# A change to a kernel

A Trainium2 kernel in raw Bass. Each change is traced through the code before it is run; then its result is given, and at the end why.

## The inputs

From the reference program:

~~~python
kernel_name = 'mk_prb_d4_jaxref_r8_775e81'
~~~

The reference program's inputs, by name, type and shape:

~~~text
L0_attn_inputs: float32 [16, 256, 128]
L0_attn_W_in: float32 [128, 512]
L0_attn_K_conv: float32 [4, 1, 256]
L0_attn_b_conv: float32 [256]
L0_attn_W_x: float32 [128, 96]
L0_attn_W_dt: float32 [64, 256]
L0_attn_b_dt: float32 [256]
L0_attn_A_log: float32 [256, 16]
L0_attn_D: float32 [256]
L0_attn_W_out: float32 [256, 128]
L0_attn_b_out: float32 [128]
L0_ffn_norm_weight: float32 [128]
L0_ffn_router_weight: float32 [16, 128]
L0_ffn_router_bias: float32 [16]
L0_ffn_fc1_weight: float32 [12, 512, 128]
L0_ffn_fc1_bias: float32 [12, 512]
L0_ffn_fc2_weight: float32 [12, 128, 512]
L0_ffn_fc2_bias: float32 [12, 128]
L0_ffn_constant_vectors: float32 [2, 128]
L1_attn_Wq: float32 [128, 128]
L1_attn_bq: float32 [128]
L1_attn_Wk: float32 [128, 128]
L1_attn_bk: float32 [128]
L1_attn_Wv: float32 [128, 128]
L1_attn_bv: float32 [128]
L1_attn_Wo: float32 [128, 128]
L1_attn_bo: float32 [128]
L1_ffn_w1: float32 [8, 352, 128]
L1_ffn_w2: float32 [8, 128, 352]
L1_ffn_w3: float32 [8, 352, 128]
L1_ffn_new_w1: float32 [1, 352, 128]
L1_ffn_new_w2: float32 [1, 128, 352]
L1_ffn_new_w3: float32 [1, 352, 128]
L1_ffn_gate_weight: float32 [8, 128]
L1_ffn_new_gate_weight: float32 [1, 128]
L1_ffn_gate_bias: float32 [1]
L2_attn_w_qkv: float32 [128, 384]
L2_attn_b_qkv: float32 [384]
L2_attn_a_q: float32 [8, 16]
L2_attn_b_q: float32 [16, 8]
L2_attn_a_v: float32 [8, 16]
L2_attn_b_v: float32 [16, 8]
L2_attn_w_proj: float32 [128, 128]
L2_attn_b_proj: float32 [128]
L2_ffn_ln_g: float32 [128]
L2_ffn_ln_b: float32 [128]
L2_ffn_attn_w: float32 [128, 128]
L2_ffn_attn_b: float32 [128]
L2_ffn_gate_w: float32 [128, 8]
L2_ffn_w1: float32 [8, 128, 512]
L2_ffn_b1: float32 [8, 512]
L2_ffn_w2: float32 [8, 512, 128]
L2_ffn_b2: float32 [8, 128]
L2_ffn_next_w: float32 [128, 128]
L2_ffn_next_b: float32 [128]
L3_attn_ln_g: float32 [128]
L3_attn_ln_b: float32 [128]
L3_attn_W_in: float32 [128, 640]
L3_attn_b_in: float32 [640]
L3_attn_W_out: float32 [256, 128]
L3_attn_b_out: float32 [128]
L3_attn_gamma_q: float32 [128]
L3_attn_beta_q: float32 [128]
L3_attn_gamma_k: float32 [128]
L3_attn_beta_k: float32 [128]
L3_ffn_wg: float32 [128, 8]
L3_ffn_w1: float32 [8, 128, 512]
L3_ffn_b1: float32 [8, 512]
L3_ffn_w2: float32 [8, 512, 128]
L3_ffn_b2: float32 [8, 128]
~~~

## The kernel

This version passes the check below. Parts that the changes do not touch are left out, as marked.

~~~python
from collections import namedtuple
from contextlib import ExitStack, contextmanager
import concourse.bass as bass
from concourse import mybir
F32 = mybir.dt.float32
BF16 = mybir.dt.bfloat16
I32 = mybir.dt.int32
ALU = mybir.AluOpType
ACT = mybir.ActivationFunctionType
AX_X = mybir.AxisListType.X
P = 128
D = 128
BATCH, T = 16, 256
N = BATCH * T
NT = N // P
QT = T // P
HEADS = 16
# ... lines 18 to 20 left out
ROW, ID, WEIGHT, BLANKS = D + 2, D, D + 1, 4
TAKEN = -1e30
EXP_CENTRE = 2e-6
DI, DS, DTR, TAPS = 256, 16, 64, 4
DC = DI // P
E0, CAP0, F0, FIRST_MLP0 = 16, 512, 512, 4
# ... lines 27 to 32 stand in the diff
FC = F0 // P
class Names:
# ... lines 35 to 47 left out
def section(nc, title, *names):
    sems = [nc.alloc_semaphore(f"{title}_{n}") for n in names]
    with ExitStack() as ctx:
        def sb(name, shape, dt=F32):
            return ctx.enter_context(nc.sbuf_tensor(f"{title}_{name}", shape, dt))
# ... lines 53 to 81 left out
def mark_rows(nc, g, marked, k, w):
    nc.gpsimd.iota(g.xn_row[:, :, ID].bitcast(I32), pattern=[[P, NT]], base=k * N, channel_multiplier=1,
                   allow_small_or_imprecise_dtypes=True).then_inc(marked, 1)
    nc.gpsimd.tensor_copy(g.xn_row[:, :, WEIGHT], w).then_inc(marked, 1)
def normalise(nc, g, title, src, dst, dst_t, scale_col=None, bias_col=None, pool_job=None,
              router=None, n_exp=0, disp=None, arriving=(), router_scale=None, prefetch=None, second=None, raw=False,
              table=None, beside=None):
    G = 4
    LB = 7
    RAW_ROOTS = 2
    with section(nc, title, "cols_in", "stats_done", "aggr_done", "var_ready", "std_ready", "rstd_step", "xn_ready",
# ... lines 93 to 115 left out
        with nc.Block() as block:
# ... lines 117 to 247 left out
            def _(act):
# ... lines 249 to 262 left out
                for b in range(NT // G):
# ... lines 264 to 267 left out
                    to = dst_t[:, b * G * P:(b + 1) * G * P]
# ... lines 269 to 301 left out
def mamba_front(nc, g, t, u, gate_d, delta, bc_d, r, disp, ybuf, scattered, f):
    SHIFTS = ((1, 0), (0, -1), (2, 1), (3, 2))
    AT_COUNT, AT_SIGMOID = 3, 3
    CH = 512
    NCH = N // CH
# ... lines 307 to 317 stand in the diff
        b_dt = s.sb("b_dt", [P, DC])
        dtx = s.sb("dtx", [P, 2, CH])
        bc = s.sb("bc", [W, 2, CH])
        with ExitStack() as early:
            job = routing(nc, g, s, lambda name, shape, dt=F32: early.enter_context(
                nc.sbuf_tensor(f"route0_{name}", shape, dt)), t, "route0", E0, 2, CAP0, FIRST_MLP0, r, banks=(4, 5),
                scale=r.r2[:])
        e = s.sb("e", [P, DC, N])
# ... lines 326 to 336 left out
        with nc.Block() as block:
            @block.sync
            def _(sp):
# ... lines 340 to 345 left out
                for k in range(2):
                    sp.dma_start(ybuf[k * N:(k + 1) * N, :].rearrange("(t p) d -> p t d", p=P),
                                 g.xn[:]).then_inc(s.rows_set, 16)
                def store_rows(ch):
                    sp.wait_ge(s.bc_done, ch + 1)
# ... lines 351 to 356 left out
                for ch in range(BESIDE, NCH):
                    store_rows(ch)
                for p in range(2):
                    sp.wait_ge(gate_out[p], BATCH // 2 * 16)
                    sp.wait_ge(bc_out[p], NCH // 2 * 16)
                sp.wait_ge(s.rows_set, 32)
            @block.gpsimd
            def _(pool):
                job.gpsimd(pool)
# ... lines 366 to 379 stand in the diff
                    x = g.xn_t[:, cols(ch)]
                    if ch == 0:
                        pe.wait_ge(s.delta_in, 64)
                    elif ch == BESIDE + 1:
                        pe.wait_ge(s.act_done, BATCH)
                    else:
                        pe.wait_ge(s.dtx_done, before(ch) + 1)
                        pe.wait_ge(s.bc_done, before(ch) + 1)
                    nc.tensor.matmul(g.ps[:, dt_bank(ch), :], w_dt_in[:], x, start=True, stop=True)
                    nc.tensor.matmul(g.ps[0:W, bc_bank(ch), :], w_bc[:], x, start=True,
                                     stop=True).then_inc(s.dt_ready, 1)
                def steps(ch):
                    pe.wait_ge(s.dtx_done, ch + 1)
                    if ch == 0:
                        pe.wait_ge(s.r_done, 1)
                    elif ch != BESIDE + 1:
                        pe.wait_ge(s.zb_done, before(ch) + 1)
# ... lines 397 to 472 left out
            def _(dve):
                def take(ch):
                    dve.wait_ge(s.dt_ready, ch + 1)
                    if ch >= 2:
                        dve.wait_ge(s.z_ready, ch - 1)
                        dve.wait_ge(bc_out[ch % 2], ch // 2 * 16)
                    nc.vector.tensor_copy(dtx[:, ch % 2], g.ps[:, dt_bank(ch), :]).then_inc(s.dtx_done, 1)
                    nc.vector.tensor_copy(bc[:, ch % 2], g.ps[0:W, bc_bank(ch), :]).then_inc(s.bc_done, 1)
                def give(ch):
                    dve.wait_ge(s.z_ready, ch + 1)
# ... lines 483 to 485 left out
                    ins.then_inc(s.zb_done, 1)
                def finish(ch):
                    dve.wait_ge(s.ln_done, ch + 1)
# ... lines 489 to 510 stand in the diff
                take(BESIDE)
                take(BESIDE + 1)
# ... lines 513 to 518 left out
                for ch in range(2, NCH - 1):
# ... lines 520 to 523 left out
def mamba_scan(nc, g, t, u, gate_d, delta, bc_d, disp, ybuf, r, scattered, f):
# ... lines 525 to 528 left out
    DA, E0_BANK, BO, E1_BANK = 0, 4, 5, 7
    Y_BANK = (3, 6)
    PIECES = TT // P
    RING, HELD, AHEAD, HELD_X = 3, 4, 6, 4
    NE, CT = E0 - FIRST_MLP0, CAP0 // P
    W2, B1, B2, WN = FC * P, 2 * FC * P, 2 * FC * P + FC, 2 * FC * P + FC + D
    FIRST, SPACING = NT - SCATTERED_IN_FRONT + 3, 6
    TURN, UP0, UP1, DOWN0, DOWN1 = 0, 2, 4, 6, 7
    A_TURN, A_UP0, A_UP1 = 2, 4, 6
    GRP, SLOTS = 4, 4
    NGRP = NT // GRP
    RESULT = DOWN1 + 5
    Q_LOAD = FIRST + SPACING * (NE - 1) + RESULT + 4
    Q_WEIGH, EACH = Q_LOAD + 2, 3
    JOINED = NB - 2
    names = [f"rows_in{j}" for j in range(NGRP)]
    with section(nc, "scan", *names, "skip_made", "zeroed", "du_ready", "bu_made",
                 "da_ready", "scan_done", "hc_ready", "sum_done", "yg_ready", "o_ready", "o_taken",
                 "gate_in", "b_in0", "b_in1", "b_in2", "b_in3", "c_in0", "c_in1", "c_in2", "c_in3", "ew_in0", "ew_in1", "ex_in0", "ex_in1", "ex_in2", "ex_in3", "turned", "xt_ready", "h_ready",
                 "act_done", "y_ready", "y_out", "stored", "weighted", "joined", "x_taken") as s:
        a_neg, d_col, w_out = f.a_neg, f.d_col, f.w_out
        d_diag = s.sb("d_diag", [P, DC, P])
        exp_centre = s.sb("exp_centre", [P, 1])
        du = s.sb("du", [P, 2, DC, TT])
        b_rows = s.sb("b_rows", [P, HELD, TT])
# ... lines 554 to 556 left out
        gate = s.sb("gate", [P, DC, TT])
        ew = s.sb("ew", [P, 2, WN])
# ... lines 559 to 565 stand in the diff
        rows_in = s.sems[:NGRP]
        join_bank = (E0_BANK, E1_BANK)
        ew_in, ex_in = (s.ew_in0, s.ew_in1), (s.ex_in0, s.ex_in1, s.ex_in2, s.ex_in3)
        b_in, c_in = (s.b_in0, s.b_in1, s.b_in2, s.b_in3), (s.c_in0, s.c_in1, s.c_in2, s.c_in3)
        def span(b):
            return slice(b * TT, (b + 1) * TT)
# ... lines 572 to 575 left out
        def phase(q, offset):
            e, rest = divmod(q - FIRST - offset, SPACING)
            return e if rest == 0 and 0 <= e < NE else None
        def weighted_at(q):
            j, rest = divmod(q - Q_WEIGH, EACH)
# ... lines 581 to 584 left out
        with nc.Block() as block:
            @block.sync
            def _(sp):
# ... lines 588 to 591 left out
                def load_b(q):
# ... lines 593 to 597 left out
                    sp.dma_start(b_rows[:, q % HELD], bc_d[:, n, span(b)].to_broadcast([P, TT])).then_inc(b_in[q % HELD], 16)
                def load_c(q):
                    if q >= NQ:
                        return
                    b, n = divmod(q, DS)
                    if q >= HELD:
                        sp.wait_ge(s.hc_ready, (q - HELD + 1) * DC)
                    sp.dma_start(c_rows[:, q % HELD], bc_d[:, DS + n, span(b)].to_broadcast([P, TT])
                                 ).then_inc(c_in[q % HELD], 16)
                def load_weights(e):
                    if e >= 2:
                        sp.wait_ge(s.y_out, e - 1)
                    sp.dma_start(ew[:, e % 2], t["f0_packed"][e]).then_inc(ew_in[e % 2], 16)
                def load_tokens(e):
                    if e >= HELD_X:
                        sp.wait_ge(s.stored, (e - HELD_X + 1) * CT * 16)
                    sp.dma_start(exin[:, e % HELD_X], disp[e * CAP0:(e + 1) * CAP0, :].rearrange("(t p) d -> p t d", p=P)
                                 ).then_inc(ex_in[e % HELD_X], 16)
                def load_rows(j):
                    if j >= SLOTS:
                        sp.wait_ge(s.joined, j - SLOTS + 1)
                    for k in range(2):
                        at = k * N + j * GRP * P
                        sp.dma_start(gb[:, j % SLOTS, k], ybuf[at:at + GRP * P, :].rearrange("(t p) d -> p t d", p=P)
                                     ).then_inc(rows_in[j], 16)
# ... lines 623 to 628 left out
                for q in range(NQ):
                    b, n = divmod(q, DS)
                    load_b(q + HELD)
                    load_c(q + HELD)
                    if q == FIRST - 2:
                        sp.wait_ge(scattered, 2 * NT * 16)
                        for e in range(HELD_X):
                            load_tokens(e)
                    e = phase(q, DOWN1 + 2)
                    if e is not None and e + 2 < NE:
                        load_weights(e + 2)
                    e = phase(q, RESULT + 4)
                    if e is not None and e + HELD_X < NE:
                        load_tokens(e + HELD_X)
                    if q == Q_LOAD:
                        sp.wait_ge(s.stored, NE * CT * 16)
                        for j in range(SLOTS):
                            load_rows(j)
                    j = joined_at(q - 1)
                    if j is not None and j + SLOTS < NGRP:
                        load_rows(j + SLOTS)
# ... lines 650 to 652 left out
            def _(pool):
# ... lines 654 to 656 left out
                                            ALU.mult).then_inc(s.du_ready, 1)
                def give_back(e, i):
# ... lines 659 to 665 stand in the diff
                for q in range(NQ):
                    b, n = divmod(q, DS)
                    if n == 0:
# ... lines 669 to 844 left out
            def _(dve):
# ... lines 846 to 859 left out
                def gated(b, c):
# ... lines 861 to 863 left out
                        if b >= 1:
                            dve.wait_ge(s.o_ready, b * PIECES)
# ... lines 866 to 874 stand in the diff
                    unit(2 * q)
                    if b >= 1 and n == 0:
# ... lines 877 to 885 left out
SCATTERED_IN_FRONT = 28
def scatter(nc, pool, done, src, disp, r, top, tiles=range(NT)):
    for i in tiles:
        for k in range(top):
            pool.indirect_dma_start(disp, bass.IndirectOffsetOnAxis(ap=r.scat_i[:, k, i:i + 1], axis=0),
                                    src[:, i, :], None, bounds_check=disp.shape[0] - 1,
                                    oob_is_err=False).then_inc(done, 16)
ROUTE = ("r_in", "r_iota", "r_step", "r_shift", "r_exp", "r_chosen", "r_pos", "r_placed", "r_done")
def mark_choice(nc, g, marked, k):
    nc.gpsimd.iota(g.xn_row[:, :, ID].bitcast(I32), pattern=[[P, NT]], base=k * N, channel_multiplier=1,
                   allow_small_or_imprecise_dtypes=True).then_inc(marked, 1)
def scatter_choice(nc, pool, done, disp, g, r, n):
    k, i = divmod(n, NT)
    pool.indirect_dma_start(disp, bass.IndirectOffsetOnAxis(ap=r.scat_i[:, k, i:i + 1], axis=0), g.xn_row[:, i, :], None,
                            bounds_check=disp.shape[0] - 1, oob_is_err=False).then_inc(done, 16)
def routing(nc, g, s, sb, t, title, n_exp, top, cap, first, r, banks=(1, 2), scale=None):
    E, K = n_exp, top
    LB, (POS, TOT) = 7, banks
    biased = title in ("route0", "route1")
# ... lines 905 to 941 left out
        ch = chosen[:].rearrange("p t e -> p (t e)")
# ... lines 943 to 1085 left out
def route_and_mix(nc, g, s, sb, t, r, k, in_done, m_out, later_loads):
# ... lines 1087 to 1096 left out
    both = Names()
    both.sync, both.scalar, both.gpsimd = job.sync, job.scalar, job.gpsimd
    both.tensor, both.vector, both.products, both.later_loads = tensor, vector, mix.products, later_loads
    return both
# ... lines 1101 to 1122 stand in the diff
        expert = {}
        def load_expert(j):
            if j < NJ:
                expert[j] = pe.value_load(r.tile_e[0:1, j:j + 1], min_val=0, max_val=E1 - 1)
# ... lines 1127 to 1136 stand in the diff
            p = j % 2
            pe.wait_ge(s.xt_ready, j + 1)
            if j >= 2:
                pe.wait_ge(s.h_ready, j - 1)
            for m in range(2):
                ins = nc.tensor.matmul(g.ps[:, 4 * p + 1 + m, 0:H1], xt[:, p, :],
                                       rows(w13[:, bass.ds(expert[j], 1), m * H1:(m + 1) * H1]), start=True, stop=True)
            ins.then_inc(s.ab_ready, 1)
        def turn_hidden(j):
            p = j % 2
            pe.wait_ge(s.h_ready, j + 1)
            if j >= 2:
                pe.wait_ge(s.ht_ready, j - 1)
            for c, (lo, n) in enumerate(H1_CUTS):
                ins = nc.tensor.transpose(g.ps[0:n, 4 * p + 3, c * P:(c + 1) * P], h[:, p, lo:lo + n], g.ident[:])
            ins.then_inc(s.ht_turned, 1)
# ... lines 1153 to 1195 left out
    def vector(dve):
        def take(j):
            if j >= NJ:
                return
            dve.wait_ge(s.turned, j + 1)
            nc.vector.tensor_copy(xt[:, j % 2, :], g.ps[:, 4 * (j % 2), 0:P]).then_inc(s.xt_ready, 1)
        def gated(j):
# ... lines 1203 to 1205 left out
            dve.wait_ge(s.a_ready, j + 1)
            if j >= 2:
                dve.wait_ge(s.ht_turned, j - 1)
            nc.vector.tensor_tensor(h[:, p, :], g.ps[:, 4 * p + 2, 0:H1], a[:, p, :], ALU.mult).then_inc(s.h_ready, 1)
        def give(j):
            if j < 0:
                return
            p = j % 2
# ... lines 1214 to 1220 stand in the diff
        for j in range(NJ):
            give(j - 2)
            take(j + 2)
            gated(j + 1)
        give(NJ - 2)
        give(NJ - 1)
# ... lines 1227 to 1233 stand in the diff
    job.sync, job.tensor, job.scalar, job.vector, job.gpsimd = sync, tensor, scalar, vector, gpsimd
    job.first_tokens = first_tokens
    return job
def layer1(nc, g, t, m_out):
    with ExitStack() as c:
        r = Names()
        r.rows_i = c.enter_context(nc.sbuf_tensor("rows1", [P, 2, NT], I32))
# ... lines 1241 to 1248 stand in the diff
        r.scattered, r.weights_in = m.scattered, m.weights_in
        w13 = c.enter_context(nc.sbuf_tensor("grouped_w13", [P, E1, 2 * H1], F32))
# ... lines 1251 to 1254 left out
        def prologue(loads, fill):
            with section(nc, "mixes", "mix_in0", "mix_in1") as mixes:
                k = lora_buffers(mixes.sb)
                def prefetch(sp):
                    lora_loads(sp, t, k, mixes.sems)
# ... lines 1260 to 1263 left out
                normalise(nc, g, "norm1", g.x, g.xn, g.xn_t, router=t["f1_gate"], n_exp=E1, disp=disp, prefetch=prefetch,
                          pool_job=pool_job, raw=True, table=ACT.Sigmoid,
                          beside=lambda s, sb: route_and_mix(nc, g, s, sb, t, r, k, mixes.sems, m_out, weights))
# ... lines 1267 to 1269 left out
def layer3(nc, g, t, out):
    with ExitStack() as c:
        r = Names()
        r.rows_i = c.enter_context(nc.sbuf_tensor("rows3", [P, 1, NT], I32))
        r.scat_i = c.enter_context(nc.sbuf_tensor("places3", [P, 1, NT], I32))
        r.w = c.enter_context(nc.sbuf_tensor("w3", [P, 1, NT], F32))
        disp = nc.dram_tensor("disp3", (E3 * CAP3, ROW), F32, kind="Internal").ap()
        ybuf = nc.dram_tensor("ybuf3", (N, D), F32, kind="Internal").ap()
# ... lines 1278 to 1280 left out
def gated_and_experts(nc, g, t, out, disp, ybuf, r):
    EC = EG // P
    STEPS = 4 * BATCH
    CUTS = ((0, 3), (3, 2))
    NC = E3 * len(CUTS)
    CT, WIDE = CAP3 // P, 3 * P
    W2, B1, B2, WN = FC * P, 2 * FC * P, 2 * FC * P + FC, 2 * FC * P + FC + D
    FIRST = 31
    HELD = 3
    GRP = 4
    NGRP = NT // GRP
# ... lines 1292 to 1294 left out
    with section(nc, "gau", *ROUTE, *names, "w_in", "xs_ready", "turned", "xt_ready",
# ... lines 1296 to 1309 left out
        ex_in, ew_in, stored = (s.ex_in0, s.ex_in1, s.ex_in2), (s.ew_in0, s.ew_in1), (s.stored0, s.stored1)
# ... lines 1311 to 1337 left out
        eyo = s.sb("eyo", [P, 2, CUTS[0][1], D])
        gb = s.sb("gb", [P, NT, D])
        gathered = s.sems[len(ROUTE):len(ROUTE) + NGRP]
# ... lines 1341 to 1348 left out
        with nc.Block() as block:
            @block.sync
            def _(sp):
# ... lines 1352 to 1370 left out
                for j in range(NGRP):
                    tiles = slice(j * GRP, (j + 1) * GRP)
                    sp.dma_start(gb[:, tiles, :], ybuf.rearrange("(t p) d -> p t d", p=P)[:, tiles, :]
                                 ).then_inc(gathered[j], 16)
                for j in range(NGRP):
                    sp.wait_ge(s.combined, (j + 1) * GRP)
                    sp.wait_ge(s.f_taken, (j + 1) * GRP // QT)
                    tiles = slice(j * GRP, (j + 1) * GRP)
# ... lines 1379 to 1382 left out
            def _(pool):
# ... lines 1384 to 1389 left out
                for i in range(NT):
                    pool.indirect_dma_start(disp, bass.IndirectOffsetOnAxis(ap=r.scat_i[:, 0, i:i + 1], axis=0),
                                            g.xn_row[:, i, :], None, bounds_check=disp.shape[0] - 1,
                                            oob_is_err=False).then_inc(s.scattered, 16)
                    nc.gpsimd.tensor_tensor(g.x[:, i, :], g.x[:, i, :], g.xn[:, i, :], ALU.add).then_inc(s.x_step, 1)
                pool.wait_ge(s.cleared, 16)
                for c in range(NC):
                    lo, n = CUTS[c % 2]
                    pool.wait_ge(s.y_out, c + 1)
                    for i in range(n):
                        place = exin[:, c // 2 % HELD, lo + i, ID:ID + 1].bitcast(I32)
                        pool.indirect_dma_start(ybuf, bass.IndirectOffsetOnAxis(ap=place, axis=0), eyo[:, c % 2, i, :],
                                                None, bounds_check=N - 1, oob_is_err=False).then_inc(stored[c % 2], 16)
# ... lines 1403 to 1703 left out
def projections(nc, g, s, sb, w, b, q_parts, k_parts, early_load):
    CH = 512
    NCH = N // CH
# ... lines 1707 to 1710 left out
    stored = (s.p_stored0, s.p_stored1, s.p_stored2, s.p_stored3)
    def sync(sp):
        for ch in range(NCH):
# ... lines 1714 to 1724 left out
        for ch in range(NCH - PB, NCH):
# ... lines 1726 to 1728 left out
        for ch in range(NCH):
# ... lines 1730 to 1758 left out
        for ch in range(NCH):
# ... lines 1760 to 1784 left out
        for ch in range(NCH):
# ... lines 1786 to 1793 left out
def attention(nc, g, title, prologue, project, wv, bv, wo, bo, q_parts, k_parts, causal, scale, moe=None, disp=None,
              ybuf=None, r=None, dense=None):
    PAIRS = HEADS // 2
    NP = BATCH * PAIRS
    NG = HEADS // 4
    LEAD = 12
    RING = 4
# ... lines 1801 to 1805 left out
    OT0, OT1, BACK, TURN, VALUES, OUT = 2, 3, 4, 5, 6, 7
    MISC = 7
    O_BANK = 6
    FILLS = BUFS + 3
# ... lines 1810 to 1819 stand in the diff
                  "f_y", "f_yt", "f_z", "f_zb", "f_zg", "f_added"]
    with section(nc, title, *names, *PROJECT, "w_in", "filled", "ones_set", "consts", "biased", "qk_in0", "qk_in1", "qk_in2", "qk_in3",
                 "mx_in0", "mx_in1", "m_ready", "m_taken", "m_step", "nm_ready", "turned_nm", "mt_ready",
                 "s_ready", "p_ready", "pv_done", "o_taken", "ot_turned", "r_step", "n_done", "back_turned",
                 "back_done", "v_ready", "vx_ready", "out_ready", "out_done", "job_done") as s:
# ... lines 1825 to 1827 left out
        bo_s = s.sb("bo", [P, D])
        qs = s.sb("qs", [P, BUFS, PAIRS, T], BF16)
# ... lines 1830 to 1838 left out
        gathered = s.sems[:NGRP]
# ... lines 1840 to 1857 left out
        def fill(pool):
# ... lines 1859 to 1864 left out
            if causal:
# ... lines 1866 to 1869 left out
                for at in (0, HR):
                    for h in range(2):
# ... lines 1872 to 1876 left out
                        nc.gpsimd.affine_select(out=q, in_=q, compare_op=ALU.is_ge, fill=-1e30, base=-h * HR,
                                                pattern=[[1, P]], channel_multiplier=-1).then_inc(s.consts, 1)
                        n_consts += 3
                pool.wait_ge(s.consts, n_consts)
# ... lines 1881 to 1884 left out
        with ExitStack() as early:
            parts = projections(nc, g, s, lambda name, shape, dt=F32: early.enter_context(
                nc.sbuf_tensor(f"{title}_{name}", shape, dt)), p_w, p_b, q_parts, k_parts, early_load)
        m = s.sb("m", [P, PAIRS, 2, QT])
        m2 = s.sb("m2", [P, QT, 2, 2, PAIRS], BF16)
        mt = s.sb("mt", [4 * PAIRS, 2, T], BF16)
        pr = s.sb("pr", [P, RING, 2, W])
        ot = s.sb("ot", [P, 2, NG, T])
        rc = s.sb("rc", [P, 2, HEADS])
        on = s.sb("on", [P, QT, D])
# ... lines 1895 to 1916 stand in the diff
            return 2 * i % 3
        steps = range(-LEAD, NP + PAIRS)
        def top(eng, b):
            eng.wait_ge(s.mt_ready, b + 1)
            for half in range(2):
                eng.dma_start(qs[half * HR + KR:half * HR + KM, b % BUFS],
                              mt[half * 2 * PAIRS:(half + 1) * 2 * PAIRS, b % 2, :]).then_inc(mx_in[b % 2], 16)
        with nc.Block() as block:
            @block.sync
            def _(sp):
# ... lines 1927 to 1933 left out
                for b in range(BATCH - 1):
# ... lines 1935 to 1937 left out
                    if b == 1 and dense:
                        job.weights(sp)
                    if b + BUFS < BATCH:
                        sp.wait_ge(s.s_ready, (b + 1) * PAIRS)
                        load(b + BUFS)
                    if moe and (b + 1) * PAIRS == MID:
                        job.first_tokens(sp)
                    if (moe or dense) and (b + 1) * PAIRS == MID:
# ... lines 1946 to 1979 stand in the diff
                if causal:
                    pe.wait_ge(s.consts, 15)
                def maximum(i):
                    b, j = divmod(i, PAIRS)
                    p, step = b % BUFS, i - LEAD
                    if j == 0:
                        pe.wait_ge(qk_in[p], (b // BUFS + 1) * LOADS)
                    if step >= 1:
                        pe.wait_ge(s.p_ready, step)
                    elif i >= 3:
                        pe.wait_ge(s.m_taken, i - 2)
# ... lines 1991 to 2150 left out
            def _(dve):
# ... lines 2152 to 2168 left out
                def split_maximum(b):
                    c = Chain(dve, s.m_step, b * (3 if causal else 1))
                    dve.wait_ge(s.m_taken, (b + 1) * PAIRS)
# ... lines 2172 to 2181 left out
                def normal(b, q):
# ... lines 2183 to 2185 left out
                    o = g.ps[:, MISC, :].rearrange("p (h i) -> p h i", i=P // 4)
                    v.reciprocal(rc[:, q, :], o[:, :, HD]).then_inc(s.r_step, 1)
# ... lines 2188 to 2201 stand in the diff
                        job.factor(dve)
                    if (moe or dense) and step == MID:
                        dve.wait_ge(s.out_done, MID // PAIRS - 1)
                        job.vector(dve)
                    if step + LEAD < NP:
                        reduce(step + LEAD)
                        if (step + LEAD) % PAIRS == PAIRS - 1:
                            split_maximum((step + LEAD) // PAIRS)
                    if b >= 1 and j in (OT0, OT1):
                        normal(b - 1, j - OT0)
                    if 0 <= b + 1 < BATCH and j == VALUES:
                        dve.wait_ge(s.v_ready, b + 2)
                        v.tensor_tensor(vx[:, (b + 1) % 2, :, :, 0:HD],
                                        g.ps[:, MISC, 0:QT * D].rearrange("p (k h d) -> p k h d", k=QT, h=HEADS),
                                        bv_s[:, None, :].to_broadcast([P, QT, D]).rearrange(
# ... lines 2217 to 2238 stand in the diff
    k.a = sb("lora_a", [P, 2, 2, P])
    k.bb = sb("lora_b", [P, 2, 2, P])
# ... lines 2241 to 2244 left out
def lora_loads(sp, t, k, in_done):
    for i, (m, wt, b) in enumerate(LORA_PARTS):
# ... lines 2247 to 2288 left out
def attn2(nc, g, t, m):
# ... lines 2290 to 2293 left out
    attention(nc, g, "att2", prologue, (m.wq[:], m.bq[:], t["a2_wk"], t["a2_bk"]), m.wv[:], m.bv[:], t["a2_wo"],
              t["a2_bo"].to_broadcast([P, D]), qp, kp, False, HD ** -0.5,
              dense=lambda s, sb: dense_experts(nc, g, s, sb, t))
def dense_experts(nc, g, s, sb, t):
    MB, RUN = 2, N // 2 // E2
    C = MB * RUN
    CT = C // P
# ... lines 2301 to 2320 left out
    w_in = (s.fw_in0, s.fw_in1)
    def tiles(e):
# ... lines 2323 to 2485 left out
def layer0(nc, g, t, x_in):
    with ExitStack() as l:
        n = (E0 - FIRST_MLP0) * CAP0
        disp = nc.dram_tensor("disp0", (n, ROW), F32, kind="Internal").ap()
        ybuf = nc.dram_tensor("ybuf0", (2 * N, D), F32, kind="Internal").ap()
# ... lines 2491 to 2496 left out
        r.const_w = l.enter_context(nc.sbuf_tensor("const_w0", [P, 2, NT], F32))
        r.scat_i = l.enter_context(nc.sbuf_tensor("places0", [P, 2, NT], I32))
# ... lines 2499 to 2527 left out
def program(nc, t, out):
    with ExitStack() as ctx:
        def sb(name, shape, dt=F32):
            return ctx.enter_context(nc.sbuf_tensor(name, shape, dt))
        g = Names()
        g.ps = ctx.enter_context(nc.psum_tensor("banks", [P, 8, 512], F32))
        g.x = sb("x_tok", [P, NT, D])
        g.xn_row = sb("xn_tok", [P, NT, ROW])
        g.xn = g.xn_row[:, :, 0:D]
        g.xn_t = sb("xn_t", [P, N])
        g.ident = sb("ident", [P, P])
        g.ident_b = sb("ident_b", [P, P], BF16)
        g.ones_b = sb("ones_b", [P, P], BF16)
        g.before = sb("before", [P, P], BF16)
# ... lines 2542 to 2605 left out
    for m, order in (("q", by_d), ("v", np.arange(D))):
# ... lines 2607 to 2621 left out
    w_in, b_in = np.asarray(i["L3_attn_W_in"]), np.asarray(i["L3_attn_b_in"])
# ... lines 2623 to 2644 left out
~~~

## The check

Each version is built for the chip and then run in the instruction-level simulator with its race detector on. The run must end, and the outputs must be finite and agree with the reference within bounds. A version can fail by a data race, a semaphore race, a deadlock, NaN or inf, wrong values, a read of memory that it has not written, or a refusal by the build. The simulator fills memory that was never written with NaN and refuses most reads of bytes that still belong to an earlier tile. The race detector takes semaphore waits and drains, with what follows from them, as order. Queue order serves between TensorE's matmuls and transposes, except in the row-tile case below; on another engine it does not order a compute instruction's write after an earlier compute instruction's read, whatever the distance. It also counts as data races, when nothing orders them, two engines on one PSUM bank and 32-partition quadrant, reads included; two matmuls from different row tiles of one tiling mode into one bank and quadrant; and two Pool instructions in which different Q7 cores both read or both write the same 16 partitions, the cores being counted from each operand's start partition. A wait on an engine's compute instruction covers its earlier compute instructions. Most reads of SBUF or PSUM bytes last written under another tensor's name are refused, padding included.

## Change 1, to the kernel above

~~~diff
--- before.py
+++ after.py
@@ -27,6 +27,7 @@
 E1, H1 = 9, 352
 H1_CUTS = [(0, 128), (128, 128), (256, 96)]
 TILES1 = (2 * N + E1 * (P - 1)) // P
+AHEAD1 = 8
 E2, F2 = 8, 512
 EG = 256
 E3, CAP3, F3 = 8, 640, 512
@@ -307,11 +308,12 @@
     W = 2 * DS
     FROM, BESIDE = 6, 5
     with section(nc, "front", *ROUTE, "xz_ready", "gate_ready", "gate_out0", "gate_out1", "act_done", "biased",
-                 "marked", "const_added", "b_out_in", "rows_set", "delta_in", "dt_ready", "dtx_done", "z_ready", "zb_done", "bc_done",
+                 "marked", "const_made", "b_out_in", "rows_set", "delta_in", "dt_ready", "dtx_done", "z_ready", "zb_done", "bc_done",
                  "bc_out0", "bc_out1", "abs_done", "exp_done", "ln_done", "delta_done", "neg_a") as s:
         gate = s.sb("gate", [P, 2, DC, T])
         b_out = s.sb("b_out", [P, D])
         consts = s.sb("consts", [P, 2, D])
+        near = s.sb("near", [P, NT, D])
         w_dt_in = s.sb("w_dt_in", [P, P])
         w_bc = s.sb("w_bc", [P, W])
         w_dt = s.sb("w_dt", [P, DI])
@@ -366,14 +368,22 @@
                 mark_choice(nc, g, s.marked, 0)
                 pool.wait_ge(s.marked, 1)
                 pool.wait_ge(s.r_placed, 1)
-                for i in range(SCATTERED_IN_FRONT):
-                    pool.wait_ge(s.act_done, min(BATCH, 3 + i // 2))
-                    for n in (2 * i, 2 * i + 1):
-                        if n == NT:
-                            pool.wait_ge(scattered, NT * 16)
-                            mark_choice(nc, g, s.marked, 1)
-                            pool.wait_ge(s.marked, 2)
-                        scatter_choice(nc, pool, scattered, disp, g, r, n)
+                def add_near(n):
+                    i, half = divmod(n, 2)
+                    to = slice(half * D // 2, (half + 1) * D // 2)
+                    if half == 0:
+                        pool.wait_ge(s.const_made, NT + i + 1)
+                    nc.gpsimd.tensor_tensor(g.x[:, i, to], g.x[:, i, to], near[:, i, to], ALU.add).then_inc(s.biased, 1)
+                for n in range(2 * SCATTERED_IN_FRONT):
+                    if n == NT:
+                        pool.wait_ge(scattered, NT * 16)
+                        mark_choice(nc, g, s.marked, 1)
+                        pool.wait_ge(s.marked, 2)
+                    pool.wait_ge(s.act_done, min(BATCH, 3 + n // 4))
+                    scatter_choice(nc, pool, scattered, disp, g, r, n)
+                    add_near(n)
+                for n in range(2 * SCATTERED_IN_FRONT, 2 * NT):
+                    add_near(n)
             @block.tensor
             def _(pe):
                 def chunk(ch):
@@ -489,22 +499,20 @@
                     d = delta[:, :, cols(ch)]
                     nc.vector.scalar_tensor_tensor(out=d, in0=d, scalar=0.0, in1=e[:, :, cols(ch)],
                                                    op0=ALU.max, op1=ALU.add).then_inc(s.delta_done, 1)
-                def add_consts(j, tiles):
+                def make_near(j, tiles):
                     for i in tiles:
-                        nc.vector.scalar_tensor_tensor(out=g.x[:, i, :], in0=consts[:, j, :], scalar=r.const_w[:, j, i:i + 1],
-                                                       in1=g.x[:, i, :], op0=ALU.mult,
-                                                       op1=ALU.add).then_inc(s.const_added, 1)
+                        nc.vector.scalar_tensor_tensor(out=near[:, i, :], in0=consts[:, j, :], scalar=r.const_w[:, j, i:i + 1],
+                                                       in1=near[:, i, :] if j else b_out[:], op0=ALU.mult,
+                                                       op1=ALU.add).then_inc(s.const_made, 1)
                 job.vector(dve)
                 dve.wait_ge(s.b_out_in, 32)
-                nc.vector.tensor_tensor(g.x[:], g.x[:], b_out[:, None, :].to_broadcast([P, NT, D]),
-                                        ALU.add).then_inc(s.biased, 1)
-                dve.wait_ge(s.biased, 1)
+                for j in range(2):
+                    if j:
+                        dve.wait_ge(s.const_made, NT)
+                    make_near(j, range(NT))
                 dve.wait_ge(s.delta_in, 64)
                 take(0)
                 for ch in range(1, BESIDE):
-                    if ch == 3:
-                        dve.wait_ge(s.const_added, NT)
-                    add_consts((ch - 1) // 2, range((ch - 1) % 2 * NT // 2, ((ch - 1) % 2 + 1) * NT // 2))
                     give(ch - 1)
                     take(ch)
                 give(BESIDE - 1)
@@ -559,7 +567,7 @@
         exin = s.sb("exin", [P, HELD_X, CT, ROW])
         ext = s.sb("ext", [P, CAP0])
         eht = s.sb("eht", [P, FC, CAP0])
-        eyo = s.sb("eyo", [P, CT, D])
+        eyo = s.sb("eyo", [P, 2, CT, D])
         free = g.xn_t[:].rearrange("p (k t) -> p k t", t=TT)
         bu = free[:, 0:AHEAD]
         gb = g.xn[:].rearrange("p (j k i) d -> p j k i d", j=SLOTS, k=2)
@@ -659,7 +667,7 @@
                     if i == 0:
                         pool.wait_ge(s.y_out, e + 1)
                     place = exin[:, e % HELD_X, i, ID:ID + 1].bitcast(I32)
-                    pool.indirect_dma_start(ybuf, bass.IndirectOffsetOnAxis(ap=place, axis=0), eyo[:, i, :], None,
+                    pool.indirect_dma_start(ybuf, bass.IndirectOffsetOnAxis(ap=place, axis=0), eyo[:, e % 2, i, :], None,
                                             bounds_check=ybuf.shape[0] - 1, oob_is_err=False).then_inc(s.stored, 16)
                 for c in range(DC):
                     inputs(0, c)
@@ -866,9 +874,9 @@
                     v.tensor_tensor(yg[:, c], g.ps[:, Y_BANK[c], :], gate[:, c], ALU.mult).then_inc(s.yg_ready, 1)
                 def take_result(e):
                     dve.wait_ge(s.y_ready, e + 1)
-                    if e >= 1:
-                        dve.wait_ge(s.stored, e * CT * 16)
-                    v.tensor_tensor(eyo[:], g.ps[:, E1_BANK, :].rearrange("p (t d) -> p t d", d=D),
+                    if e >= 2:
+                        dve.wait_ge(s.stored, (e - 1) * CT * 16)
+                    v.tensor_tensor(eyo[:, e % 2], g.ps[:, E1_BANK, :].rearrange("p (t d) -> p t d", d=D),
                                     ew[:, e % 2, None, B2:B2 + D].to_broadcast([P, CT, D]), ALU.add).then_inc(s.y_out, 1)
                 for q in range(NQ):
                     b, n = divmod(q, DS)
@@ -1101,22 +1109,23 @@
 def grouped(nc, g, s, sb, disp, ybuf, r, w13, w2):
     NJ = TILES1
     NH = len(H1_CUTS)
-    xin = sb("xin", [P, 2, D])
+    xin = sb("xin", [P, AHEAD1, ROW])
     xt = sb("xt", [P, 2, P])
     a = sb("a", [P, 2, H1])
     h = sb("h", [P, 2, H1])
     ht = sb("ht", [P, 2, NH, P])
     yo = sb("yo", [P, 2, D])
-    x_in, stored = (s.x_in0, s.x_in1), (s.stored0, s.stored1)
+    x_in = (s.x_in0, s.x_in1, s.x_in2, s.x_in3, s.x_in4, s.x_in5, s.x_in6, s.x_in7)
+    stored = (s.stored0, s.stored1)
     def load_tokens(sp, j):
-        sp.dma_start(xin[:, j % 2, :], disp[j * P:(j + 1) * P, :]).then_inc(x_in[j % 2], 16)
+        sp.dma_start(xin[:, j % AHEAD1, :], disp[j * P:(j + 1) * P, :]).then_inc(x_in[j % AHEAD1], 16)
     def first_tokens(sp):
         sp.wait_ge(r.scattered, 2 * NT * 16)
-        for j in range(2):
+        for j in range(AHEAD1):
             load_tokens(sp, j)
     def sync(sp):
-        for j in range(2, NJ):
-            sp.wait_ge(s.turned, j - 1)
+        for j in range(AHEAD1, NJ):
+            sp.wait_ge(stored[j % 2], ((j - AHEAD1) // 2 + 1) * 16)
             load_tokens(sp, j)
     def tensor(pe):
         pe.wait_ge(r.weights_in, 32)
@@ -1127,10 +1136,10 @@
         def transpose(j):
             if j >= NJ:
                 return
-            pe.wait_ge(x_in[j % 2], (j // 2 + 1) * 16)
+            pe.wait_ge(x_in[j % AHEAD1], (j // AHEAD1 + 1) * 16)
             if j >= 4:
                 pe.wait_ge(s.y_out, j - 3)
-            nc.tensor.transpose(g.ps[:, 4 * (j % 2), 0:P], xin[:, j % 2, :], g.ident[:]).then_inc(s.turned, 1)
+            nc.tensor.transpose(g.ps[:, 4 * (j % 2), 0:P], xin[:, j % AHEAD1, 0:D], g.ident[:]).then_inc(s.turned, 1)
         def up(j):
             if j >= NJ:
                 return
@@ -1214,7 +1223,8 @@
             dve.wait_ge(s.y_ready, j + 1)
             if j >= 2:
                 dve.wait_ge(stored[p], j // 2 * 16)
-            nc.vector.tensor_copy(yo[:, p, :], g.ps[:, 4 * p, P:2 * P]).then_inc(s.y_out, 1)
+            nc.vector.tensor_scalar(yo[:, p, :], g.ps[:, 4 * p, P:2 * P], xin[:, j % AHEAD1, WEIGHT:WEIGHT + 1], None,
+                                    ALU.mult).then_inc(s.y_out, 1)
         take(0)
         take(1)
         gated(0)
@@ -1227,7 +1237,9 @@
     def gpsimd(pool):
         for j in range(NJ):
             pool.wait_ge(s.y_out, j + 1)
-            pool.dma_start(ybuf[j * P:(j + 1) * P, :], yo[:, j % 2, :]).then_inc(stored[j % 2], 16)
+            pool.indirect_dma_start(ybuf, bass.IndirectOffsetOnAxis(ap=xin[:, j % AHEAD1, ID:ID + 1].bitcast(I32), axis=0),
+                                    yo[:, j % 2, :], None, bounds_check=2 * N - 1,
+                                    oob_is_err=False).then_inc(stored[j % 2], 16)
         for p in range(2):
             pool.wait_ge(stored[p], len(range(p, NJ, 2)) * 16)
     job = Names()
@@ -1241,8 +1253,8 @@
         r.scat_i = c.enter_context(nc.sbuf_tensor("places1", [P, 2, NT], I32))
         r.w = c.enter_context(nc.sbuf_tensor("w1", [P, 2, NT], F32))
         r.tile_e = c.enter_context(nc.sbuf_tensor("tile_e", [1, TILES1], I32))
-        disp = nc.dram_tensor("disp1", (TILES1 * P, D), F32, kind="Internal").ap()
-        ybuf = nc.dram_tensor("ybuf1", (TILES1 * P, D), F32, kind="Internal").ap()
+        disp = nc.dram_tensor("disp1", (TILES1 * P, ROW), F32, kind="Internal").ap()
+        ybuf = nc.dram_tensor("ybuf1", (2 * N, D), F32, kind="Internal").ap()
         qp = nc.dram_tensor("q1_parts", (3, D, N), BF16, kind="Internal").ap()
         kp = nc.dram_tensor("k1_parts", (3, D, N), BF16, kind="Internal").ap()
         m = c.enter_context(section(nc, "moe1", "scattered", "weights_in"))
@@ -1810,10 +1822,11 @@
     MID = (6 if moe else 4) * PAIRS
     GRP = 4
     NGRP = NT // GRP
+    FIRST_GRP = MID // PAIRS // 2
     NCH = N // 512
     names = [f"gathered{j}" for j in range(NGRP)]
     if moe:
-        names += ["x_in0", "x_in1", "turned", "xt_ready", "ab_ready", "a_ready", "h_ready", "ht_turned", "ht_ready",
+        names += [f"x_in{j}" for j in range(AHEAD1)] + ["marked", "paired", "turned", "xt_ready", "ab_ready", "a_ready", "h_ready", "ht_turned", "ht_ready",
                   "y_ready", "y_out", "stored0", "stored1", "combined"]
     if dense:
         names += ["fc_in", "fw_in0", "fw_in1", "f_r2", "f_sqrt", "f_xs", "f_turned", "f_x2", "f_att", "f_xa", "f_up", "f_act",
@@ -1895,22 +1908,10 @@
         on_t = s.sb("on_t", [P, T])
         if moe:
             gb = s.sb("gb", [P, NT, D])
-            gathered_rows = (g.xn, gb)
+            result_rows = (g.xn, gb)
             job = moe(s, s.sb)
         if dense:
             job = dense(s, s.sb)
-        def fetch_step(n):
-            return MID + 1 + n * 9 // 8
-        def due_sums(step):
-            if not moe:
-                return []
-            n = step - (fetch_step(2 * GRP - 1) + 5)
-            j, i = divmod(n, 9)
-            if 0 <= j < NGRP and i < 2 * GRP:
-                return [j * 2 * GRP + i]
-            return []
-        def last_sums():
-            return range(sum(len(due_sums(step)) for step in steps), 2 * NT) if moe else []
         def m_slot(i):
             return (2 * (i - LEAD) + 1) % 3
         def s_slot(i):
@@ -1946,34 +1947,67 @@
                         job.sync(sp)
             @block.gpsimd
             def _(pool):
-                def add_bias():
+                def add_bias(i):
+                    nc.gpsimd.tensor_tensor(g.x[:, i, :], g.x[:, i, :], bo_s[:], ALU.add).then_inc(s.biased, 1)
+                def mark(k):
+                    if k:
+                        pool.wait_ge(r.scattered, k * NT * 16)
+                    mark_rows(nc, g, s.marked, k, r.w[:, k, :])
+                    pool.wait_ge(s.marked, 2 * k + 2)
+                def load_results(j):
+                    tiles = slice(j * GRP, (j + 1) * GRP)
+                    for k in range(2):
+                        pool.dma_start(result_rows[k][:, tiles, :], ybuf[k * N:(k + 1) * N, :].rearrange(
+                            "(t p) d -> p t d", p=P)[:, tiles, :]).then_inc(gathered[j], 16)
+                def add_results(n, j, piece):
+                    both, h = divmod(piece, 2)
+                    tiles = slice(j * GRP + h * QT, j * GRP + (h + 1) * QT)
+                    if both == 0:
+                        pool.wait_ge(gathered[j], 32)
+                        nc.gpsimd.tensor_tensor(result_rows[0][:, tiles, :], result_rows[0][:, tiles, :],
+                                                result_rows[1][:, tiles, :], ALU.add).then_inc(s.paired, 1)
+                    else:
+                        pool.wait_ge(s.paired, 2 * n + h + 1)
+                        if j < FIRST_GRP:
+                            pool.wait_ge(s.out_done, 2 * j + h + 1)
+                        nc.gpsimd.tensor_tensor(g.x[:, tiles, :], g.x[:, tiles, :], result_rows[0][:, tiles, :],
+                                                ALU.add).then_inc(s.combined, 1)
+                if dense:
                     pool.wait_ge(s.w_in, 64)
                     pool.wait_ge(s.p_low, NCH)
                     for i in range(0, NT, 2):
                         nc.gpsimd.tensor_tensor(g.x[:, i:i + 2, :], g.x[:, i:i + 2, :],
-                                                bo_s[:, None, :].to_broadcast([P, 2, D]), ALU.add).then_inc(s.biased, 1)
-                if dense:
-                    add_bias()
+                                                bo_s[:, None, :].to_broadcast([P, 2, D]), ALU.add).then_inc(s.biased, 2)
                     job.gpsimd(pool)
                 if moe:
-                    for i in range(NT):
-                        if 1 <= i < NCH:
-                            pool.wait_ge(s.p_low, i)
-                        elif NCH <= i < NCH + LEAD // 3:
-                            pool.wait_ge(s.m_taken, 3 * (i - NCH + 1))
-                        elif i >= NCH + LEAD // 3:
-                            pool.wait_ge(s.p_ready, 2 * (i - NCH - LEAD // 3) + 1)
-                        scatter(nc, pool, r.scattered, g.xn, disp, r, 2, range(i, i + 1))
-                        if i == NCH:
-                            add_bias()
+                    for n in range(2 * NT):
+                        i, (k, tile) = n // 2, divmod(n, NT)
+                        if n % 2 == 0:
+                            if 1 <= i < NCH:
+                                pool.wait_ge(s.p_low, i)
+                            elif NCH <= i < NCH + LEAD // 3:
+                                pool.wait_ge(s.m_taken, 3 * (i - NCH + 1))
+                            elif i >= NCH + LEAD // 3:
+                                pool.wait_ge(s.p_ready, 2 * (i - NCH - LEAD // 3) + 1)
+                        if tile == 0:
+                            mark(k)
+                        if n == 2 * NCH:
+                            pool.wait_ge(s.w_in, 64)
+                        pool.indirect_dma_start(disp, bass.IndirectOffsetOnAxis(ap=r.scat_i[:, k, tile:tile + 1], axis=0),
+                                                g.xn_row[:, tile, :], None, bounds_check=disp.shape[0] - 1,
+                                                oob_is_err=False).then_inc(r.scattered, 16)
+                        if 2 * NCH <= n < 2 * NCH + NT:
+                            add_bias(n - 2 * NCH)
                     job.gpsimd(pool)
-                    for n in range(2 * NT):
-                        i, k = divmod(n, 2)
-                        pool.wait_ge(s.s_ready, fetch_step(n))
-                        pool.indirect_dma_start(gathered_rows[k][:, i, :], None, ybuf,
-                                                bass.IndirectOffsetOnAxis(ap=r.rows_i[:, k, i:i + 1], axis=0),
-                                                bounds_check=ybuf.shape[0] - 1,
-                                                oob_is_err=False).then_inc(gathered[i // GRP], 16)
+                    order = [*range(FIRST_GRP, NGRP), *range(FIRST_GRP)]
+                    load_results(order[0])
+                    pool.wait_ge(s.biased, NT)
+                    for n, j in enumerate(order):
+                        for piece in range(4):
+                            pool.wait_ge(s.p_ready, MID + 3 + 8 * n + 2 * piece)
+                            if piece == 0 and n + 1 < NGRP:
+                                load_results(order[n + 1])
+                            add_results(n, j, piece)
             @block.tensor
             def _(pe):
                 parts.tensor(pe)
@@ -2188,14 +2222,6 @@
                     dve.wait_ge(s.r_step, 2 * b + q + 1)
                     v.tensor_tensor(on[:, q, :].rearrange("p (h d) -> p h d", d=HD), o[:, :, 0:HD],
                                     rc[:, q, :, None].to_broadcast([P, HEADS, HD]), ALU.mult).then_inc(s.n_done, 1)
-                def sum_rows(n):
-                    i, k = divmod(n, 2)
-                    dve.wait_ge(gathered[i // GRP], 2 * GRP * 16)
-                    if n >= 1:
-                        dve.wait_ge(s.combined, n)
-                    v.scalar_tensor_tensor(out=g.x[:, i, :], in0=gathered_rows[k][:, i, :], scalar=r.w[:, k, i:i + 1],
-                                           in1=g.x[:, i, :], op0=ALU.mult, op1=ALU.add).then_inc(s.combined, 1)
-                sums = 0
                 for step in steps:
                     b, j = divmod(step, PAIRS)
                     if dense and step == 0:
@@ -2217,22 +2243,14 @@
                                             "p k (h d) -> p k h d", h=HEADS), ALU.add).then_inc(s.vx_ready, 1)
                     if b >= 1 and j == OUT:
                         dve.wait_ge(s.out_ready, b)
-                        if b == 1:
-                            dve.wait_ge(s.biased, NT // 2)
-                        if sums:
-                            dve.wait_ge(s.combined, sums)
+                        dve.wait_ge(s.biased, QT * b)
+                        if moe and b - 1 >= 2 * FIRST_GRP:
+                            dve.wait_ge(s.combined, b - 2 * FIRST_GRP)
                         if dense and step >= MID:
                             dve.wait_ge(s.f_added, E2)
                         xs = g.x[:, (b - 1) * QT:b * QT, :]
                         v.tensor_tensor(xs, xs, g.ps[:, MISC, 0:QT * D].rearrange("p (k d) -> p k d", k=QT),
                                         ALU.add).then_inc(s.out_done, 1)
-                    for n in due_sums(step):
-                        dve.wait_ge(s.out_done, b if j >= OUT else b - 1)
-                        sum_rows(n)
-                        sums += 1
-                for n in last_sums():
-                    dve.wait_ge(s.out_done, BATCH)
-                    sum_rows(n)
 LORA_PARTS = (("lq", "a2_wq_t", "a2_bq"), ("lv", "a2_wv_t", "a2_bv"))
 def lora_buffers(sb):
     k = Names()
~~~

### Trace

1. The diff, in order:
   - `AHEAD1 = 8` is a new constant.
   - Front: semaphore `const_added` becomes `const_made`; new `near` [128, 32, 128] F32, 16 KiB a partition.
   - Front Pool: scatters interleaved with half-tile adds of `near` into `g.x`, incrementing `biased`.
   - Front DVE: `add_consts` and the whole-`g.x` bias add go; `make_near` builds `near`.
   - Scan: `eyo` gets two slots (2 KiB more); `give_back` and `take_result` index `e % 2`; the wait on `stored` is relaxed by one expert.
   - Grouped: `xin` has 8 slots of ROW; eight `x_in` semaphores; reload waits on `stored`; result weighted by the `WEIGHT` column and scattered by the `ID` column.
   - Layer 1: `disp1` ROW wide; `ybuf1` 2N rows.
   - Attention: DVE sums go; Pool marks rows, loads results and adds; `combined`, `biased`, `paired`, `marked` recounted.

2. Front, `near`. Pass j=0 writes `near[:, i]` from `b_out` with 32 increments; `dve.wait_ge(s.const_made, NT)` precedes pass j=1, which reads it. Pool at tile i waits 32+i+1: 33 for tile 0, 64 for tile 31. Each tile's second half follows on the same engine and is covered by the same wait. Halves are columns 0:64 and 64:128, disjoint, all from partition 0, so each Q7 core keeps its own partitions. No other printed front line touches `g.x`.

3. Do removed waits matter? `dve.wait_ge(s.biased, 1)` also covered the instructions of `job.vector`, including any DVE write of `r.const_w`. Now only `b_out_in` stands between `job.vector` and the first read of `r.const_w`. The writer is in left-out lines (943 to 1085), and whether the job itself waits there is not shown. This remains an open possibility. The front's space total cannot be formed from the printed lines.

4. Front Pool marking: at n=32 it waits `scattered` 512, with exactly 32 scatters of 16 issued, then rewrites ID. The count has no later scatter in flight, so it is exact. Last n is 55; adds 56 to 63 follow, reaching tile 31.

5. Scan, `eyo`. Each expert issues CT = 512//128 = 4 scatters, 64 counts, all on one semaphore `s.stored`. `take_result(e)` reuses slot e%2, last read by scatters of e-2. Scatters of 0..e-2 total (e-1)*64, and the wait is `(e - 1) * CT * 16`. For e=2 it is 64; for e=11 it is 640. Arithmetically that is right if those increments come first.

6. Can other increments meet that wait? `give_back(e, i)` is printed whole: its only wait is `pool.wait_ge(s.y_out, e + 1)`. For e=1, `y_out` 2 comes from `take_result(1)`, which now has no wait on `stored` at all. So expert 1's scatters may be issued while expert 0's four are still in flight. Then `take_result(2)` waits for 64, which can be filled by a mixture of expert 0's and expert 1's increments. The Trainium skill's DMA page says just this of two DMAs in flight sharing one semaphore: early engine completions of the later one fill the count, and one semaphore per in-flight slot is called for. Nor does one queue order completion.

7. What closed it before? `take_result(e)` waited `e * CT * 16`, so scatters of e-1 had all landed before `y_out` reached e+1 and scatters of e were issued. At most one expert's scatters were in flight. That line is now the relaxed one.

8. Does another path supply the order? SP's `load_tokens(e + 4)` waits `stored` (e+1)*64 at phase RESULT+4, and SP then goes on to later `load_b`. If Pool needed such a later `b_rows` before issuing the scatters of e+1, the order could come back; Pool's loop placement is left out. But that load exists only while `e + HELD_X < NE`, with NE = 12, so for e up to 7. After e = 8 no SP wait on `stored` occurs until `Q_LOAD`, which waits for the total of 768. For e = 10, the wait is 576 (experts 0..8); expert 9's scatters need only `y_out` 10. That comes from `take_result(9)`, whose wait is 512 (experts 0..7). Nothing printed makes expert 8's scatters precede expert 9's. So the wait at 576 can be met by different increments, and slot 0 can be overwritten while expert 8's scatter still reads it.

9. SP's own wait is exposed too: `load_tokens(4)` waits 64 and refills `exin` slot 0. Expert 1's increments may count toward it.

10. Grouped, for comparison: 72 tiles. Load j=8 waits `stored[0]` 16, j=9 `stored[1]` 16, j=71 `stored[1]` 512. Tile j-6, next on the same semaphore, is given only after DVE waits `stored[p]` (j-6)//2*16; for j=8 that is 16. Hence one scatter per semaphore is outstanding, and no mixture arises. The `xin` weight reaches DVE through `x_in`, `turned` and `y_ready`. The scalar [P,1] F32 operand with a PSUM input is legal.

11. Blank rows of `disp1` need an ID out of bounds; the filling lines are left out, so nothing is concluded.

12. Attention: `mark(1)` waits `scattered` 512 with 32 issued; `marked` goes 2, then 4. `order` is 3..7, 0..2. DVE at b=7 needs `combined` 1, which is group 3, h=0; Pool reaches it at `p_ready` 55, before step 63. At b=16 it needs 10, supplied by groups 3..7 (two each). Groups 0..2 wait `out_done` up to 6. `biased` by 1 per tile gives 2b at OUT; dense adds 2 per pair. Group loads use one semaphore each, with 32 as the total. The counts agree and no cycle appears.

13. Weighing: the scan's `stored` wait is an intermediate count on a semaphore shared by two experts' scatters that the relaxation newly lets overlap. The same defect implies a possible data race on `eyo`, but the ambiguous wait is what comes first. The `r.const_w` order is a weaker, unseen risk. The forecast is a semaphore race in the scan.

Verdict before the run: it fails with a semaphore race (chance of passing: 20 in 100).

### Result

The version failed with a semaphore race.

~~~text
SemaphoreRace: SP (I-1658) waits for semaphore $149 scan_stored >= 64, which can be met by Pool (I-2252) (incremented it to 16), Pool (I-2260) (incremented it to 32), Pool (I-2269) (incremented it to 48), Pool (I-2277) (incremented it to 64) and also by Pool (I-2269) (incremented it to 48), Pool (I-2277) (incremented it to 64), Pool (I-2297) (incremented it to 80), Pool (I-2305) (incremented it to 96): on hardware the wait may pass after either.
~~~

## Trying a fix

Step 9 found it, with step 6's mechanism: SP (I-1658) is the wait for 64 in `load_tokens(4)`; Pool I-2252 to I-2277 are expert 0's four scatters, I-2297 and I-2305 expert 1's. Making `give_back` await earlier experts' landing orders every such wait and keeps both `eyo` slots.

~~~diff
--- before.py
+++ after.py
@@ -667,4 +667,6 @@
                     if i == 0:
                         pool.wait_ge(s.y_out, e + 1)
+                        if e >= 1:
+                            pool.wait_ge(s.stored, e * CT * 16)
                     place = exin[:, e % HELD_X, i, ID:ID + 1].bitcast(I32)
                     pool.indirect_dma_start(ybuf, bass.IndirectOffsetOnAxis(ap=place, axis=0), eyo[:, e % 2, i, :], None,
~~~

Expert e's scatters now follow all 64 * e earlier counts, so an uncounted increment comes after the counted ones, for SP and for `take_result` alike. Pool waits only for scatters it has already issued, so no cycle arises, and no space is added. What remains is a fault the first one hid: the unseen order of `r.const_w` writes before `make_near`, or the left-out filling of `disp1`'s blank rows. Chance of passing: 77 in 100.

The patched version passed the check.

The run bears out the step 6 and 9 mechanism in the simulator; it was not run on a chip. The patch cures the fault but orders more than two slots need: it gives up overlapping consecutive experts' scatters, and Pool waits. Both `eyo` slots stay. Splitting `stored` by parity, with SP's waits recounted, is another possible remedy. Giving I-2252 to I-2305 to experts guesses at Pool's left-out loop; "a fault the first one hid" did not appear.

## Why change 1 failed

The rule, from the message and the Trainium skill's DMA page: DMAs in flight on one semaphore can fill each other's count. An uncounted increment is safe when ordered after the wait, or after the counted increments. Before the change, `take_result` gave the latter by waiting `e * CT * 16`. On a chip, `exin` or `eyo` could be overwritten while a scatter still needs it: harm is possible, not run.

The trace in hindsight. The forecast was right. Step 6 decided it, with step 7 naming what had protected the count. Step 9 named the wait that was reported; step 8's example at e = 10 has, by the printed lines, the same defect but is not the one reported.

Step 3's doubt about `r.const_w` and step 11's about blank rows rested on left-out lines. The patched version leaves both places alone and passes, so neither fails the check. The race on `eyo` that step 13 held possible is absent there: the count that frees a slot can no longer be filled by a later expert's scatters.

To carry over. When a buffer of DMA results gains a second slot and its reuse wait is relaxed, check every wait on the shared completion semaphore: an intermediate count is sound only if each increment it does not count is ordered after the wait or after the increments it counts.
